# Re-tiling the convolution's PSUM accumulators from row halves to column halves, with the matmul loops and the three PSUM readers adjusted to match

A Trainium2 kernel in raw Bass, reviewed for correctness before it was run.

## The reference

~~~python
import numpy as np
import jax
import jax.numpy as jnp
def _softmax(x, axis=-1):
    return jax.nn.softmax(x, axis=axis)
def _gelu(x):
    return jax.nn.gelu(x, approximate=True)
def _silu(x):
    return jax.nn.silu(x)
def _sigmoid(x):
    return jax.nn.sigmoid(x)
def _layernorm(x, axis=-1, eps=1e-5):
    m = jnp.mean(x, axis=axis, keepdims=True)
    v = jnp.var(x, axis=axis, keepdims=True)
    return (x - m) / jnp.sqrt(v + eps)
def _scatter_add(tgt, idx, src, axis=0):
    return tgt.at[idx].add(src)
def _segment_sum(src, seg, n):
    return jax.ops.segment_sum(src, seg, n)
kernel_name = 'mk_conv_preact_d1_conv_nchw96_1ca507'
def setup_inputs(seed: int = 0):
    np.random.seed(seed)
    _w = jnp.asarray
    def _rec_inputs():
        import jax
        import jax.numpy as jnp
        _gk = jax.random.key(seed)
        x = -0.0001476 + 0.9999 * jax.random.normal(jax.random.fold_in(_gk, 1), (8, 96, 224, 224), jnp.float32)
        return x
    x = _rec_inputs()
    def _L0_conv_setup():
        import jax, jax.numpy as jnp
        import numpy as np
        WT_LEVELS = 3
        def haar2d(x):
            a = x[:, :, 0::2, 0::2]
            b = x[:, :, 0::2, 1::2]
            c = x[:, :, 1::2, 0::2]
            d = x[:, :, 1::2, 1::2]
            ll = (a + b + c + d) * 0.5
            lh = (a - b + c - d) * 0.5
            hl = (a + b - c - d) * 0.5
            hh = (a - b - c + d) * 0.5
            return jnp.stack([ll, lh, hl, hh], axis=2)
        def ihaar2d(co):
            ll, lh, hl, hh = (co[:, :, 0], co[:, :, 1], co[:, :, 2], co[:, :, 3])
            a = (ll + lh + hl + hh) * 0.5
            b = (ll - lh + hl - hh) * 0.5
            c = (ll + lh - hl - hh) * 0.5
            d = (ll - lh - hl + hh) * 0.5
            B, C, h, w = ll.shape
            top = jnp.stack([a, b], axis=-1).reshape(B, C, h, 2 * w)
            bot = jnp.stack([c, d], axis=-1).reshape(B, C, h, 2 * w)
            return jnp.stack([top, bot], axis=3).reshape(B, C, 2 * h, 2 * w)
        def dwconv(x, w):
            return jax.lax.conv_general_dilated(x, w, (1, 1), 'SAME', dimension_numbers=('NCHW', 'OIHW', 'NCHW'), feature_group_count=x.shape[1])
        key = jax.random.key(seed)
        ks = jax.random.split(key, 5)
        B, C, H, W, K, L = (8, 96, 224, 224, 5, WT_LEVELS)
        x = jax.random.normal(ks[0], (B, C, H, W), jnp.float32)
        base_w = jax.random.normal(ks[1], (C, 1, K, K), jnp.float32) * 0.1
        base_b = jax.random.normal(ks[2], (C,), jnp.float32) * 0.01
        base_scale = jnp.ones((1, C, 1, 1), jnp.float32)
        wconv_w = jax.random.normal(ks[3], (L, 4 * C, 1, K, K), jnp.float32) * 0.1
        wscale = jnp.full((L, 1, 4 * C, 1, 1), 0.1, jnp.float32)
        return {'x': x, 'base_w': base_w, 'base_b': base_b, 'base_scale': base_scale, 'wconv_w': wconv_w, 'wscale': wscale}
    _L0_conv_all = _L0_conv_setup()
    _L0_conv_in = {k: v for k, v in _L0_conv_all.items() if k in ('base_w', 'base_b', 'base_scale', 'wconv_w', 'wscale', )}
    del _L0_conv_all
    return {
        "x": x,
        "L0_conv_base_w": _L0_conv_in["base_w"],
        "L0_conv_base_b": _L0_conv_in["base_b"],
        "L0_conv_base_scale": _L0_conv_in["base_scale"],
        "L0_conv_wconv_w": _L0_conv_in["wconv_w"],
        "L0_conv_wscale": _L0_conv_in["wscale"],
    }
def reference(x, L0_conv_base_w, L0_conv_base_b, L0_conv_base_scale, L0_conv_wconv_w, L0_conv_wscale):
    import jax
    import jax.numpy as jnp
    def _L0_conv_ref(x, base_w, base_b, base_scale, wconv_w, wscale):
        import jax, jax.numpy as jnp
        import numpy as np
        WT_LEVELS = 3
        def haar2d(x):
            a = x[:, :, 0::2, 0::2]
            b = x[:, :, 0::2, 1::2]
            c = x[:, :, 1::2, 0::2]
            d = x[:, :, 1::2, 1::2]
            ll = (a + b + c + d) * 0.5
            lh = (a - b + c - d) * 0.5
            hl = (a + b - c - d) * 0.5
            hh = (a - b - c + d) * 0.5
            return jnp.stack([ll, lh, hl, hh], axis=2)
        def ihaar2d(co):
            ll, lh, hl, hh = (co[:, :, 0], co[:, :, 1], co[:, :, 2], co[:, :, 3])
            a = (ll + lh + hl + hh) * 0.5
            b = (ll - lh + hl - hh) * 0.5
            c = (ll + lh - hl - hh) * 0.5
            d = (ll - lh - hl + hh) * 0.5
            B, C, h, w = ll.shape
            top = jnp.stack([a, b], axis=-1).reshape(B, C, h, 2 * w)
            bot = jnp.stack([c, d], axis=-1).reshape(B, C, h, 2 * w)
            return jnp.stack([top, bot], axis=3).reshape(B, C, 2 * h, 2 * w)
        def dwconv(x, w):
            return jax.lax.conv_general_dilated(x, w, (1, 1), 'SAME', dimension_numbers=('NCHW', 'OIHW', 'NCHW'), feature_group_count=x.shape[1])
        B, C, H, W = x.shape
        cur = x
        level_coeffs = []
        for i in range(WT_LEVELS):
            co = haar2d(cur)
            cur = co[:, :, 0]
            h, w = co.shape[-2:]
            flat = co.reshape(B, C * 4, h, w)
            flat = dwconv(flat, wconv_w[i]) * wscale[i]
            level_coeffs.append(flat.reshape(B, C, 4, h, w))
        next_ll = jnp.zeros_like(level_coeffs[-1][:, :, 0])
        for i in reversed(range(WT_LEVELS)):
            co = level_coeffs[i].at[:, :, 0].add(next_ll)
            next_ll = ihaar2d(co)
        base = dwconv(x, base_w) * base_scale + base_b.reshape(1, C, 1, 1)
        return base + next_ll
    def _gn(v, G=32, eps=1e-5):
        B_, C_, H_, W_ = v.shape
        g = v.reshape(B_, G, C_ // G, H_, W_)
        m = jnp.mean(g, axis=(2, 3, 4), keepdims=True)
        s = jnp.var(g, axis=(2, 3, 4), keepdims=True)
        return ((g - m) / jnp.sqrt(s + eps)).reshape(v.shape)
    def _ln_c(v, eps=1e-6):
        m = jnp.mean(v, axis=1, keepdims=True)
        s = jnp.var(v, axis=1, keepdims=True)
        return (v - m) / jnp.sqrt(s + eps)
    def _ln_t(v, eps=1e-5):
        m = jnp.mean(v, axis=-1, keepdims=True)
        s = jnp.var(v, axis=-1, keepdims=True)
        return (v - m) / jnp.sqrt(s + eps)
    def _to_tokens(v):
        B_, C_, H_, W_ = v.shape
        return v.reshape(B_, C_, H_ * W_).transpose(0, 2, 1)
    def _from_tokens(t, like):
        B_, C_, H_, W_ = like.shape
        return t.transpose(0, 2, 1).reshape(B_, C_, H_, W_)
    x = x + _L0_conv_ref(_gn(x), L0_conv_base_w, L0_conv_base_b, L0_conv_base_scale, L0_conv_wconv_w, L0_conv_wscale)
    return x
_drawn_inputs = setup_inputs
def setup_inputs(seed=0):
    import zlib
    import numpy as np
    out = dict(_drawn_inputs(seed))
    spreads = {'L0_conv_base_scale': (1.0, 0.2), 'L0_conv_wscale': (0.10000000149011612, 0.6)}
    factors = {'L0_conv_base_b': 6.488}
    for name, (base, spread) in spreads.items():
        noise = np.random.default_rng([zlib.crc32(name.encode()), seed]).standard_normal(out[name].shape)
        drawn = base * np.exp(spread * noise) if base else spread * noise
        out[name] = jnp.asarray(drawn.astype(out[name].dtype))
    for name, factor in factors.items():
        out[name] = (out[name] * factor).astype(out[name].dtype)
    return out
~~~

## The kernel before

This version passed the check below.

~~~python
from contextlib import ExitStack
import concourse.bass as bass
from concourse import mybir
def build(nc, x, base_w, base_b, base_scale, wconv_w, wscale, ident_c, avg_c, mask_c, out):
    f32 = mybir.dt.float32
    f16 = mybir.dt.float16
    ALU = mybir.AluOpType
    ACT = mybir.ActivationFunctionType
    B, C, H, W = x.shape
    GC = 3
    G = C // GC
    RC, CC = 8, 16
    KS = 5
    REACH = 4
    WIN_R, WIN_C = RC + 2 * REACH, CC + 2 * REACH
    PATCH = 2 * KS
    PAD_R, PAD_C = RC - 2, CC - 2
    TAB_R, TAB_C = PATCH + 2 * PAD_R, PATCH + 2 * PAD_C
    LV = 3
    S_X, S_W = 4.0, 256.0
    HALVES = 2
    IMG = B // HALVES
    PITCH = 32
    CR = H // RC
    NB = W // CC
    HB = NB // 2
    HC = W // 2
    ROW = RC * W
    UNITS = 6
    SLOTS = 6
    AHEAD = 2
    TURNS = C // SLOTS
    EPS = 1e-5
    CELL = LV * 2 * SLOTS
    Q4 = 4 * HC
    MEAN_UNIT, VAR_UNIT = 2, 3
    MEAN_AT, VAR_AT = 508, 510
    ctx = ExitStack()
    with ctx:
        def sb(name, shape, dt=f32):
            return ctx.enter_context(nc.sbuf_tensor(name, shape, dt))
        def sem(name):
            return ctx.enter_context(nc.semaphore(name))
        X = sb("X", [128, SLOTS, HALVES, ROW])
        XN = sb("XN", [128, 2, HALVES, ROW])
        RS = sb("RS", [128, ROW // 2])
        D1 = sb("D1", [128, HALVES, Q4])
        D1p = sb("D1p", [128, 2 * Q4])
        B1 = sb("B1", [128, 2 * Q4])
        RS2 = sb("RS2", [128, Q4])
        D2 = sb("D2", [128, Q4 // 2])
        D2p = sb("D2p", [64, Q4])
        B2 = sb("B2", [128, 4, RC, CC])
        XH = sb("XH", [128, HALVES, NB, 130], f16)
        XL = sb("XL", [128, HALVES, NB, 130], f16)
        XH1 = sb("XH1", [128, HB, 130], f16)
        XL1 = sb("XL1", [128, HB, 130], f16)
        XH2 = sb("XH2", [128, 4, 66], f16)
        XL2 = sb("XL2", [128, 4, 66], f16)
        TL = sb("TL", [128, WIN_R, WIN_C, LV, 2, SLOTS], f16)
        TW = sb("TW", [128, 2, LV, 2, WIN_R, WIN_C], f16)
        N2q = sb("N2q", [64, Q4])
        N2m = sb("N2m", [128, Q4 // 2])
        N1r = sb("N1r", [128, 2 * Q4])
        N1m = sb("N1m", [128, HALVES, Q4])
        ident = sb("ident", [128, 128])
        avg = sb("avg", [128, 128])
        mask = sb("mask", [128, 1])
        bias = sb("bias", [128, C])
        ST = sb("ST", [128, HALVES, GC * 4, 6])
        MV = sb("MV", [128, HALVES, 2])
        GM = sb("GM", [128, HALVES])
        SQ = sb("SQ", [128, 4, HALVES])
        RG = sb("RG", [128, HALVES])
        spare = sb("spare", [128, 1])
        ZT = sb("ZT", [PATCH * PATCH, 4, TURNS, LV, 2, SLOTS], f16)
        O = [[ctx.enter_context(nc.psum_tensor(f"O{p}{b}", [128, 512], f32)) for b in range(2)] for p in range(2)]
        S = [[ctx.enter_context(nc.psum_tensor(f"S{p}{b}", [128, 512], f32)) for b in range(2)] for p in range(2)]
        xn_flat = XN[:, :, :, :].rearrange("p a h n -> p (a h n)")
        off = [0]
        def carve(n):
            off[0] += n
            return xn_flat[0:C, off[0] - n:off[0]]
        WCf, AAf, HHf = carve(LV * 4 * 25), carve(LV * 4 * 25), carve(LV * 4 * 25)
        BWf, WSf, BSf, ZZf = carve(25), carve(LV * 4), carve(1), carve(LV * 4 * PATCH * PATCH)
        zero_n = TURNS * 4 * TAB_R * TAB_C * CELL // 128 // 2
        zeros = xn_flat[:, off[0] + 1:off[0] + 1 + zero_n // 2].bitcast(f16)
        table = nc.dram_tensor("table", [TURNS, 4, TAB_R, TAB_C, CELL], f16, kind="Internal")
        consts_in = sem("consts_in")
        weights_in = sem("weights_in")
        cleared = sem("cleared")
        zeros_ready = sem("zeros_ready")
        pads_clear = sem("pads_clear")
        table_zero = sem("table_zero")
        table_first = sem("table_first")
        table_rest = sem("table_rest")
        chain = sem("chain")
        z_ready = sem("z_ready")
        z_turned = sem("z_turned")
        z_high = sem("z_high")
        z_low = sem("z_low")
        x_in = [sem(f"x_in{s}") for s in range(SLOTS)]
        stored = [sem(f"stored{s}") for s in range(SLOTS)]
        tl_in = sem("tl_in")
        tw_done = sem("tw_done")
        mv_ready = sem("mv_ready")
        vq_ready = sem("vq_ready")
        xn_done = sem("xn_done")
        d1_done = sem("d1_done")
        rs_done = sem("rs_done")
        d1p_in = sem("d1p_in")
        b1_done = sem("b1_done")
        d2_done = sem("d2_done")
        d2p_in = sem("d2p_in")
        b2_done = sem("b2_done")
        turned = sem("turned")
        high = sem("high")
        low = sem("low")
        mm_done = sem("mm_done")
        fin = sem("fin")
        n2q_done = sem("n2q_done")
        rs2_done = sem("rs2_done")
        stat_step = sem("stat_step")
        root_done = sem("root_done")
        var_first = sem("var_first")
        stat_mm = sem("stat_mm")
        n1r_evac = sem("n1r_evac")
        n2m_in = sem("n2m_in")
        n1r_done = sem("n1r_done")
        n1m_in = sem("n1m_in")
        xadd_done = sem("xadd_done")
        block = ctx.enter_context(nc.Block())
        def wait(eng, s, per_channel, i, k, const=0):
            v = i * (per_channel * SLOTS) + (per_channel * k + const)
            if not isinstance(v, int) or v > 0:
                eng.wait_ge(s, v)
        def count(per_channel, i, k, const=0):
            return i * (per_channel * SLOTS) + (per_channel * k + const)
        XDMA = 16 * B
        TLDMA = 16 * RC * 2
        def first_of(i, k):
            return isinstance(i, int) and i == 0 and k == 0
        def past_end(i, k):
            return isinstance(i, int) and i * SLOTS + k >= C
        @block.sync
        def _(sp):
            def held(value):
                return value if isinstance(value, int) else sp.compute_val(value)
            def held_address(elements, size):
                at = held(elements)
                held(at * size)
                return at
            def wait_held(s, value):
                if not isinstance(value, int) or value > 0:
                    sp.wait_ge(s, value)
            def plane(t, b, at):
                return bass.AP(t.tensor, at + b * C * H * W, [[ROW, CR], [1, ROW]])
            def load_x(i, k):
                s = k % SLOTS
                at = held_address((i * SLOTS + k) * (H * W), 4)
                before = held(count(0, 0, 0, (i + k // SLOTS) * XDMA))
                wait_held(stored[s], before)
                for b in range(B):
                    h, bb = b // IMG, b % IMG
                    sp.dma_start(X[PITCH * bb:PITCH * bb + CR, s, h, :], plane(x, b, at)).then_inc(x_in[s], 16)
            def store_x(i, k):
                s = k % SLOTS
                at = held_address((i * SLOTS + k) * (H * W), 4)
                full = held(count(1, i, k, 1))
                wait_held(xadd_done, full)
                for b in range(B):
                    h, bb = b // IMG, b % IMG
                    sp.dma_start(plane(out, b, at), X[PITCH * bb:PITCH * bb + CR, s, h, :]).then_inc(stored[s], 16)
            def load_matrices(i, t, rows=range(RC)):
                corner = PAD_R * TAB_C * CELL
                at = held_address((i + t) * (4 * TAB_R * TAB_C * CELL) + corner, 2)
                packed = held(count(1, i + t, 0))
                wait_held(tw_done, packed)
                for r in rows:
                    for pc in range(2):
                        fixed = ((2 * (r % 2) + pc) * TAB_R - 2 * (r // 2)) * TAB_C * CELL
                        src = bass.AP(table, at + fixed, [[2 * CELL, CC // 2], [TAB_C * CELL, WIN_R],
                                                          [1, WIN_C * CELL]])
                        dst = TL[CC * r + pc:CC * r + CC:2, :, :, :, :, :]
                        sp.dma_start(dst.rearrange("p r c l a s -> p r (c l a s)"), src).then_inc(tl_in, 16)
            def d1_move(i, k):
                v, w = held(count(1, i, k, 1)), held(count(1, i, k))
                wait_held(d1_done, v)
                wait_held(b1_done, w)
                wait_held(d2_done, w)
                for h in range(HALVES):
                    sp.dma_start(D1p[64 * h:64 * h + 64, :], D1[:, h, :]).then_inc(d1p_in, 16)
            def d2_move(i, k):
                v, w = held(count(1, i, k, 1)), held(count(1, i, k))
                wait_held(d2_done, v)
                wait_held(b2_done, w)
                sp.dma_start(D2p[:, :], D2[:, :]).then_inc(d2p_in, 16)
            def n2_move(i, k):
                v, w = held(count(1, i, k, 1)), held(count(1, i, k))
                wait_held(n2q_done, v)
                wait_held(n1r_done, w)
                sp.dma_start(N2m[:, :], N2q[:, :]).then_inc(n2m_in, 16)
            def n1_move(i, k):
                v, w = held(count(1, i, k, 1)), held(count(1, i, k))
                wait_held(n1r_done, v)
                wait_held(xadd_done, w)
                for h in range(HALVES):
                    sp.dma_start(N1m[:, h, :], N1r[64 * h:64 * h + 64, :]).then_inc(n1m_in, 16)
            sp.dma_start(WCf.rearrange("c (l n) -> c l n", l=LV),
                         wconv_w.rearrange("l (c s) a b -> c l (s a b)", s=4)).then_inc(weights_in, 16)
            sp.dma_start(BWf, base_w.rearrange("c a b -> c (a b)")).then_inc(weights_in, 16)
            sp.dma_start(WSf.rearrange("c (l n) -> c l n", l=LV),
                         wscale.rearrange("l (c s) -> c l s", s=4)).then_inc(weights_in, 16)
            sp.dma_start(BSf, base_scale.rearrange("(c o) -> c o", o=1)).then_inc(weights_in, 16)
            sp.dma_start(ident[:, :], ident_c).then_inc(consts_in, 16)
            sp.dma_start(avg[:, :], avg_c).then_inc(consts_in, 16)
            sp.dma_start(mask[:, :], mask_c).then_inc(consts_in, 16)
            sp.dma_start(bias[:, :], base_b.partition_broadcast(128)).then_inc(consts_in, 16)
            sp.wait_ge(cleared, 3)
            for k in range(GC):
                load_x(0, k)
            flat = table.ap().rearrange("g q r c n -> (g q r c n)").rearrange("(a p n) -> a p n", a=2, p=128)
            sp.wait_ge(zeros_ready, 1)
            for a in range(2):
                sp.dma_start(flat[a], zeros).then_inc(table_zero, 16)
            load_x(0, GC)
            sp.wait_ge(table_zero, 32)
            sp.wait_ge(z_low, LV)
            def write_table(turns, s):
                for t in turns:
                    for q in range(4):
                        stored_q = 2 * (q // 2) + 1 - q % 2
                        dst = table.ap()[t, stored_q, PAD_R:PAD_R + PATCH, PAD_C:PAD_C + PATCH, :]
                        sp.dma_start(dst, ZT[:, q, t, :, :, :].rearrange("p l a s -> p (l a s)")).then_inc(s, 16)
            write_table([0], table_first)
            sp.wait_ge(table_first, 16 * 4)
            load_matrices(0, 0)
            d1_move(0, 0)
            d2_move(0, 0)
            def turn(i):
                for k in range(SLOTS):
                    if not first_of(i, k):
                        n1_move(i, k - 1)
                    if not past_end(i, k + 4):
                        load_x(i, k + 4)
                    if not past_end(i, k + 1):
                        d1_move(i, k + 1)
                    matrices = k == SLOTS - 2 and not past_end(i + 1, 0)
                    if matrices:
                        sp.wait_ge(table_rest, 16 * 4 * (TURNS - 1))
                        load_matrices(i, 1, range(0, RC // 2))
                    n2_move(i, k)
                    if not past_end(i, k + 1):
                        d2_move(i, k + 1)
                    if matrices:
                        load_matrices(i, 1, range(RC // 2, RC))
                    if not first_of(i, k):
                        store_x(i, k - 1)
                    if isinstance(i, int) and i == 0 and 0 < k < 4:
                        write_table(range(1 + 5 * (k - 1), 1 + 5 * k), table_rest)
            turn(0)
            with sp.Fori(1, TURNS - 1) as i:
                turn(i)
            turn(TURNS - 1)
            n1_move(TURNS, -1)
            store_x(TURNS, -1)
            for s in range(SLOTS):
                sp.wait_ge(stored[s], TURNS * XDMA)
        @block.gpsimd
        def _(pool):
            nc.gpsimd.memset(X[:, 4:6, :, :], 0.0).then_inc(cleared, 1)
            def d1_sum(i, k):
                wait(pool, xn_done, 1, i, k, 1)
                wait(pool, d1p_in, 32, i, k)
                for h in range(HALVES):
                    if h == 0:
                        wait(pool, d1_done, 1, i, k)
                    else:
                        wait(pool, rs_done, 3, i, k, 2)
                    v = XN[:, k % 2, h, :].rearrange("p (jr two c) -> p jr two c", two=2, c=CC)
                    nc.gpsimd.tensor_tensor(RS[:, :].rearrange("p (jr c) -> p jr c", c=CC), v[:, :, 0, :],
                                            v[:, :, 1, :], ALU.add).then_inc(rs_done, 1)
                    wait(pool, rs_done, 3, i, k, 2 * h + 1)
                    t = RS[:, :].rearrange("p (j r q two) -> p r j q two", j=NB, r=4, two=2)
                    o = D1[:, h, :].rearrange("p (r j q) -> p r j q", r=4, q=CC // 2)[:, :, :, ::-1]
                    nc.gpsimd.tensor_tensor(o, t[:, :, :, :, 0], t[:, :, :, :, 1],
                                            ALU.add).then_inc(d1_done if h else rs_done, 1)
            def d2_sum(i, k):
                wait(pool, d1p_in, 32, i, k, 32)
                wait(pool, d2p_in, 16, i, k)
                v = D1p[:, :].rearrange("p (r two c) -> p r two c", two=2, c=HC)
                nc.gpsimd.tensor_tensor(RS2[:, :].rearrange("p (r c) -> p r c", r=4), v[:, :, 0, :], v[:, :, 1, :],
                                        ALU.add).then_inc(rs2_done, 1)
                wait(pool, rs2_done, 1, i, k, 1)
                t = RS2[:, :].rearrange("p (n two) -> p n two", two=2)
                nc.gpsimd.tensor_tensor(D2[:, :], t[:, :, 0], t[:, :, 1], ALU.add).then_inc(d2_done, 1)
            def up(v, cols):
                return v.rearrange("p (r c o) -> p r c o", r=4, o=1).to_broadcast([128, 4, cols, 2])
            def n1_add(i, k):
                wait(pool, n2m_in, 16, i, k, 16)
                wait(pool, n1r_evac, 1, i, k, 1)
                v = N1r[:, :].rearrange("p (r two c d) -> p r two c d", two=2, c=HC // 2, d=2)
                for a in range(2):
                    op = nc.gpsimd.tensor_tensor(v[:, :, a, :, :], v[:, :, a, :, :], up(N2m[:, :], HC // 2), ALU.add)
                op.then_inc(n1r_done, 1)
            def x_add(i, k):
                wait(pool, n1m_in, 32, i, k, 32)
                wait(pool, fin, 4, i, k, 4)
                for h in range(HALVES):
                    v = X[:, k % SLOTS, h, :].rearrange("p (r two c d) -> p r two c d", two=2, c=HC, d=2)
                    for a in range(2):
                        op = nc.gpsimd.tensor_tensor(v[:, :, a, :, :], v[:, :, a, :, :], up(N1m[:, h, :], HC), ALU.add)
                op.then_inc(xadd_done, 1)
            d1_sum(0, 0)
            d2_sum(0, 0)
            def turn(i):
                for k in range(SLOTS):
                    if not first_of(i, k):
                        n1_add(i, k - 1)
                    if not past_end(i, k + 1):
                        d1_sum(i, k + 1)
                    if not first_of(i, k):
                        x_add(i, k - 1)
                    if not past_end(i, k + 1):
                        d2_sum(i, k + 1)
            turn(0)
            with pool.Fori(1, TURNS - 1) as i:
                turn(i)
            turn(TURNS - 1)
            n1_add(TURNS, -1)
            x_add(TURNS, -1)
        def split_dst(u, hi):
            if u < 4:
                h, c = u // 2, u % 2
                return (XH if hi else XL)[:, h, HB * c:HB * c + HB, 1:129]
            if u == 4:
                return (XH2 if hi else XL2)[:, :, 1:65]
            return (XH1 if hi else XL1)[:, :, 1:129]
        def banks(u):
            return [(0, 2), (2, 4)] if u == 4 else [(0, 4), (4, 7)]
        def rows_of(u):
            return 64 if u == 4 else 128
        def split_wait(eng, u, i, k):
            last = (2, 2, 4, 4, 5, 6)[u] - UNITS
            wait(eng, mm_done, UNITS, i, k, last)
        @block.scalar
        def _(act):
            nc.scalar.memzero(X[:, 2:4, :, :]).then_inc(cleared, 1)
            for lv in range(LV):
                act.wait_ge(z_turned, lv + 1)
                src = S[lv // 2][lv % 2][0:PATCH * PATCH, 0:4 * C].rearrange("p (t s) -> p t s", s=SLOTS)
                dst = ZT[:, :, :, lv, 0, :].rearrange("p q t s -> p (q t) s")
                nc.scalar.activation(dst, src, ACT.Copy).then_inc(z_high, 1)
            def high_part(i, k, u):
                split_wait(act, u, i, k)
                for b, (j0, j1) in enumerate(banks(u)):
                    wait(act, turned, 2 * UNITS, i, k, 2 * u + b + 1)
                    src = S[u % 2][b][:, 0:(j1 - j0) * 128].rearrange("p (j m) -> p j m", m=128)[:, :, 0:rows_of(u)]
                    nc.scalar.activation(split_dst(u, True)[:, j0:j1, :], src, ACT.Copy).then_inc(high, 1)
            def pack(i, k, lv):
                if lv == 0:
                    act.wait_ge(tl_in, (i + k // SLOTS + 1) * TLDMA)
                    wait(act, mm_done, UNITS, i, k - 1)
                src = TL[:, :, :, lv, :, k % SLOTS].rearrange("p r c a -> p a (r c)")
                dst = TW[:, k % 2, lv, :, :, :].rearrange("p a r c -> p a (r c)")
                op = nc.scalar.activation(dst, src, ACT.Copy)
                if lv == LV - 1:
                    op.then_inc(tw_done, 1)
            def b1_copy(i, k):
                wait(act, d1p_in, 32, i, k, 32)
                wait(act, turned, 2 * UNITS, i, k - 1, 2 * UNITS)
                src = D1p[:, :].rearrange("p (r j c) -> p r j c", r=RC, c=CC)
                dst = B1[:, :].rearrange("p (j r c) -> p r j c", r=RC, c=CC)[:, :, :, ::-1]
                nc.scalar.activation(dst, src, ACT.Copy).then_inc(b1_done, 1)
            def b2_copy(i, k):
                wait(act, d2p_in, 16, i, k, 16)
                wait(act, turned, 2 * UNITS, i, k - 1, 2 * UNITS - 2)
                v = D2p[:, :].rearrange("p (r c) -> p r c", r=RC)
                src = v[:, :, 0:48].rearrange("p r (j c) -> p r j c", c=CC)
                dst = B2[0:64, 0:3, :, :].rearrange("p j r c -> p r j c")[:, :, :, ::-1]
                nc.scalar.activation(dst, src, ACT.Copy)
                nc.scalar.activation(B2[0:64, 3, :, 8:16][:, :, ::-1], v[:, :, 48:56], ACT.Copy).then_inc(b2_done, 1)
            def n2_evac(i, k):
                wait(act, mm_done, UNITS, i, k, 5)
                wait(act, n2m_in, 16, i, k)
                for b in range(2):
                    op = nc.scalar.activation(N2q[:, b * 224:b * 224 + 224], O[0][b][0:64, 0:224], ACT.Copy,
                                              scale=0.25 / (4 * S_X * S_W))
                op.then_inc(n2q_done, 1)
            def n1_evac(i, k):
                wait(act, mm_done, UNITS, i, k, 6)
                wait(act, n1m_in, 32, i, k)
                for b in range(2):
                    op = nc.scalar.activation(N1r[:, b * Q4:b * Q4 + Q4], O[1][b][:, 0:Q4], ACT.Identity,
                                              scale=0.5 / (2 * S_X * S_W), bias=bias[:, bass.ds(i * SLOTS + k, 1)])
                op.then_inc(n1r_evac, 1)
            def root():
                nc.scalar.activation(SQ[:, 1, :], SQ[:, 0, :], ACT.Sqrt).then_inc(root_done, 1)
            act.wait_ge(var_first, 1)
            root()
            act.wait_ge(pads_clear, 7)
            act.wait_ge(consts_in, 64)
            for u in range(AHEAD):
                high_part(0, 0, u)
            for lv in range(LV):
                pack(0, 0, lv)
            def turn(i):
                for k in range(SLOTS):
                    for u in range(UNITS):
                        v = u + AHEAD
                        if not past_end(i, k + v // UNITS):
                            high_part(i, k + v // UNITS, v % UNITS)
                        if v == VAR_UNIT and k % GC == GC - 1 and not past_end(i, k + 1):
                            wait(act, low, 2 * UNITS, i, k, 2 * v + 2)
                            root()
                        if k < SLOTS - 1 and u < LV:
                            pack(i, k + 1, u)
                        if k == SLOTS - 1 and u >= UNITS - LV and not past_end(i, k + 1):
                            pack(i, k + 1, u - (UNITS - LV))
                        if u == 0:
                            b2_copy(i, k)
                        if u == 1:
                            b1_copy(i, k)
                        if u == 4:
                            n2_evac(i, k)
                    n1_evac(i, k)
            turn(0)
            with act.Fori(1, TURNS - 1) as i:
                turn(i)
            turn(TURNS - 1)
        @block.vector
        def _(dve):
            links = [0]
            def link(op):
                links[0] += 1
                op.then_inc(chain, 1)
                dve.wait_ge(chain, links[0])
            nc.vector.memset(X[:, 0:2, :, :], 0.0).then_inc(cleared, 1)
            nc.vector.memset(zeros, 0.0).then_inc(zeros_ready, 1)
            for t in (XH, XL):
                nc.vector.memset(t[:, :, :, :], 0.0).then_inc(pads_clear, 1)
            for t in (XH1, XL1, XH2, XL2):
                nc.vector.memset(t[:, :, :], 0.0).then_inc(pads_clear, 1)
            nc.vector.memset(B2[:, :, :, :], 0.0).then_inc(pads_clear, 1)
            dve.wait_ge(weights_in, 64)
            WC = WCf.rearrange("c (ls n) -> c ls n", n=25)
            link(nc.vector.tensor_tensor(WC, WC, WSf.rearrange("c (ls o) -> c ls o", o=1)
                                         .to_broadcast([C, LV * 4, 25]), ALU.mult))
            W4 = WCf.rearrange("c (lp two n) -> c lp two n", two=2, n=25)
            A4 = AAf.rearrange("c (lp two n) -> c lp two n", two=2, n=25)
            link(nc.vector.tensor_tensor(A4[:, :, 0, :], W4[:, :, 0, :], W4[:, :, 1, :], ALU.add))
            link(nc.vector.tensor_tensor(A4[:, :, 1, :], W4[:, :, 0, :], W4[:, :, 1, :], ALU.subtract))
            A2 = AAf.rearrange("c (l two n) -> c l two n", l=LV, two=2)
            H2 = HHf.rearrange("c (l two n) -> c l two n", l=LV, two=2)
            link(nc.vector.tensor_tensor(H2[:, :, 0, :], A2[:, :, 0, :], A2[:, :, 1, :], ALU.add))
            link(nc.vector.tensor_tensor(H2[:, :, 1, :], A2[:, :, 0, :], A2[:, :, 1, :], ALU.subtract))
            HV = HHf.rearrange("c (l x a b) -> c l x a b", l=LV, x=4, a=KS)
            Z = ZZf.rearrange("c (l q a b) -> c l q a b", l=LV, q=4, a=PATCH)
            for q in range(4):
                for o in range(4):
                    link(nc.vector.tensor_scalar(Z[:, :, q, o // 2::2, o % 2::2], HV[:, :, q ^ o, :, :],
                                                 0.25 * S_W, None, ALU.mult))
            BW = BWf.rearrange("c (a b) -> c a b", a=KS)
            link(nc.vector.tensor_scalar(BWf, BWf, BSf, S_W, ALU.mult, ALU.mult))
            for q in range(4):
                t = Z[:, 0, q, q // 2 + 2:q // 2 + 2 + KS, q % 2 + 2:q % 2 + 2 + KS]
                op = nc.vector.tensor_tensor(t, t, BW, ALU.add)
                if q == 3:
                    op.then_inc(z_ready, 1)
                else:
                    link(op)
            for lv in range(LV):
                dve.wait_ge(z_high, lv + 1)
                src = S[lv // 2][lv % 2][0:PATCH * PATCH, 0:4 * C].rearrange("p (t s) -> p t s", s=SLOTS)
                z = ZT[:, :, :, lv, :, :].rearrange("p q t a s -> p (q t) a s")
                nc.vector.tensor_tensor(z[:, :, 1, :], src, z[:, :, 0, :], ALU.subtract).then_inc(z_low, 1)
            def chan_stats(i, k, h):
                dve.wait_ge(x_in[k % SLOTS], (i + k // SLOTS + 1) * XDMA)
                for c in range(4):
                    op = nc.vector.bn_stats(ST[:, h, 4 * (k % GC) + c, :], X[:, k % SLOTS, h, c * Q4:(c + 1) * Q4])
                return op
            STEPS = 8
            def step(op, i, gk, n):
                op.then_inc(stat_step, 1)
                dve.wait_ge(stat_step, i * (2 * STEPS) + (gk * STEPS + n))
            def stats_mean(last, i, gk):
                step(last, i, gk, 1)
                nc.vector.memset(spare[:, :], 0.0)
                for h in range(HALVES):
                    op = nc.vector.bn_aggr(MV[:, h, :], ST[:, h, :, :].rearrange("p a b -> p (a b)"))
                op.then_inc(mv_ready, 1)
            def take_mean(bank):
                return nc.vector.tensor_copy(GM[:, :], bank[:, MEAN_AT:MEAN_AT + HALVES])
            def stats_var(i, gk):
                step(nc.vector.tensor_tensor(SQ[:, 0, :], MV[:, :, 0], GM[:, :], ALU.subtract), i, gk, 2)
                step(nc.vector.tensor_tensor(SQ[:, 1, :], SQ[:, 0, :], SQ[:, 0, :], ALU.mult), i, gk, 3)
                nc.vector.tensor_tensor(SQ[:, 2, :], SQ[:, 1, :], MV[:, :, 1], ALU.add).then_inc(vq_ready, 1)
            def take_var(bank):
                return nc.vector.tensor_scalar(SQ[:, 0, :], bank[:, VAR_AT:VAR_AT + HALVES], EPS, None, ALU.add)
            def stats_scale(i, gk):
                dve.wait_ge(root_done, i * 2 + (gk + 1))
                step(nc.vector.reciprocal(SQ[:, 1, :], SQ[:, 1, :]), i, gk, 4)
                step(nc.vector.tensor_tensor(SQ[:, 3, :], SQ[:, 1, :], SQ[:, 1, :], ALU.mult), i, gk, 5)
                step(nc.vector.tensor_tensor(SQ[:, 3, :], SQ[:, 3, :], SQ[:, 0, :], ALU.mult), i, gk, 6)
                step(nc.vector.tensor_scalar(SQ[:, 3, :], SQ[:, 3, :], -0.5, 1.5, ALU.mult, ALU.add), i, gk, 7)
                step(nc.vector.scalar_tensor_tensor(RG[:, :], SQ[:, 1, :], mask[:, 0:1], SQ[:, 3, :], ALU.mult,
                                                    ALU.mult), i, gk, 8)
            def normalise(i, k):
                wait(dve, turned, 2 * UNITS, i, k - 2, 8)
                wait(dve, d1_done, 1, i, k - 1)
                for h in range(HALVES):
                    src = X[:, k % SLOTS, h, :].rearrange("p (r j c) -> p r j c", r=RC, c=CC)
                    dst = XN[:, k % 2, h, :].rearrange("p (j r c) -> p r j c", r=RC, c=CC)[:, :, :, ::-1]
                    op = nc.vector.tensor_scalar(dst, src, GM[:, h:h + 1], RG[:, h:h + 1], ALU.subtract, ALU.mult)
                op.then_inc(xn_done, 1)
            def low_part(i, k, u):
                for b, (j0, j1) in enumerate(banks(u)):
                    wait(dve, high, 2 * UNITS, i, k, 2 * u + b + 1)
                    src = S[u % 2][b][:, 0:(j1 - j0) * 128].rearrange("p (j m) -> p j m", m=128)[:, :, 0:rows_of(u)]
                    op = nc.vector.tensor_tensor(split_dst(u, False)[:, j0:j1, :], src,
                                                 split_dst(u, True)[:, j0:j1, :], ALU.subtract)
                    if b == 0:
                        op.then_inc(low, 1)
                return op
            def final(i, k, u):
                wait(dve, mm_done, UNITS, i, k, u + 1)
                h, c = u // 2, u % 2
                for b in range(2):
                    t = X[:, k % SLOTS, h, :].rearrange("p (b r w) -> p b r w", b=2, r=4)[:, b, :, HC * c:HC * c + HC]
                    op = nc.vector.scalar_tensor_tensor(t, O[u % 2][b][:, 0:Q4].rearrange("p (r w) -> p r w", r=4),
                                                        1.0 / (S_X * S_W), t, ALU.mult, ALU.add)
                op.then_inc(fin, 1)
            dve.wait_ge(consts_in, 64)
            for k in range(GC):
                for h in range(HALVES):
                    last = chan_stats(0, k, h)
            stats_mean(last, 0, 0)
            dve.wait_ge(stat_mm, 1)
            link(take_mean(S[1][1]))
            stats_var(0, 0)
            dve.wait_ge(stat_mm, 2)
            take_var(S[1][1]).then_inc(var_first, 1)
            stats_scale(0, 0)
            dve.wait_ge(table_zero, 32)
            normalise(0, 0)
            dve.wait_ge(pads_clear, 7)
            for u in range(AHEAD):
                low_part(0, 0, u).then_inc(low, 1)
            def turn(i):
                for k in range(SLOTS):
                    kk, gk = k % GC, k // GC + 1
                    more = not past_end(i, k - kk + GC)
                    if kk == GC - 1 and more:
                        stats_mean(last_stats, i, gk)
                    if kk < GC - 1:
                        normalise(i, k + 1)
                    for u in range(UNITS):
                        v = u + AHEAD
                        if not past_end(i, k + v // UNITS):
                            last = low_part(i, k + v // UNITS, v % UNITS)
                            if more and kk == GC - 1 and v in (MEAN_UNIT, VAR_UNIT):
                                take = take_mean if v == MEAN_UNIT else take_var
                                take(S[v % 2][1]).then_inc(low, 1)
                                wait(dve, low, 2 * UNITS, i, k, 2 * v + 2)
                                if v == MEAN_UNIT:
                                    stats_var(i, gk)
                                else:
                                    stats_scale(i, gk)
                                    normalise(i, k + 1)
                            else:
                                last.then_inc(low, 1)
                        if more and kk < GC - 1 and u in (1, 3):
                            chan_stats(i, k + GC, u // 2)
                        if more and kk == GC - 2 and u >= UNITS - 2:
                            last_stats = chan_stats(i, k + GC + 1, u - (UNITS - 2))
                        if u < 4:
                            final(i, k, u)
            turn(0)
            with dve.Fori(1, TURNS - 1) as i:
                turn(i)
            turn(TURNS - 1)
        @block.tensor
        def _(pe):
            def average(i, gk, var, bank):
                pe.wait_ge(vq_ready if var else mv_ready, i * 2 + (gk + 1))
                rhs, at = (SQ[:, 2, :], VAR_AT) if var else (MV[:, :, 0], MEAN_AT)
                return nc.tensor.matmul(bank[:, at:at + HALVES], avg[:, :], rhs, start=True, stop=True)
            def transposes(i, k, u, stat=None):
                if u < 4:
                    wait(pe, xn_done, 1, i, k, 1)
                elif u == 4:
                    wait(pe, b2_done, 1, i, k, 1)
                else:
                    wait(pe, b1_done, 1, i, k, 1)
                for b, (j0, j1) in enumerate(banks(u)):
                    wait(pe, low, 2 * UNITS, i, k, 2 * (u - 2) + b + 1)
                    bank = S[u % 2][b]
                    for j in range(j0, j1):
                        if u < 4:
                            src = XN[:, k % 2, u // 2, 128 * (HB * (u % 2) + j):128 * (HB * (u % 2) + j) + 128]
                        elif u == 4:
                            src = B2[:, j, :, :].rearrange("p r c -> p (r c)")
                        else:
                            src = B1[:, 128 * j:128 * j + 128]
                        op = nc.tensor.transpose(bank[:, (j - j0) * 128:(j - j0) * 128 + 128], src, ident[:, :])
                    if b == 1 and stat is not None:
                        op = average(i, stat[0], stat[1], bank)
                    op.then_inc(turned, 1)
            def products(i, k, u):
                if u < 4:
                    lv, width, c0 = 0, HC, HC * (u % 2)
                    hi, lo = XH[:, u // 2, :, :], XL[:, u // 2, :, :]
                    nblk = NB
                    wait(pe, low, 2 * UNITS, i, k, 2 * (u // 2 * 2 + 2))
                elif u == 4:
                    lv, width, c0, nblk, hi, lo = 2, W // 4, 0, 4, XH2, XL2
                    wait(pe, low, 2 * UNITS, i, k, 2 * u + 2)
                else:
                    lv, width, c0, nblk, hi, lo = 1, HC, 0, HB, XH1, XL1
                    wait(pe, low, 2 * UNITS, i, k, 2 * u + 2)
                m = rows_of(u)
                if u == 0:
                    wait(pe, n2q_done, 1, i, k)
                elif u == 1:
                    wait(pe, n1r_evac, 1, i, k)
                else:
                    wait(pe, fin, 4, i, k, u - 1)
                if u == 0:
                    wait(pe, tw_done, 1, i, k, 1)
                begun = [False, False]
                def product(j, part, wp, dy, b, r0, rows):
                    a0 = max(CC * j - REACH, c0)
                    a1 = min(CC * j - REACH + WIN_C, c0 + width)
                    if a1 <= a0:
                        return None
                    w0 = a0 - (CC * j - REACH)
                    lhs = (lo if part else hi)[rows, j, 1 + dy:1 + dy + m]
                    rhs = TW[rows, k % 2, lv, wp, r0:r0 + 4, w0:w0 + a1 - a0]
                    dst = O[u % 2][b][0:m, 0:4 * width].rearrange("p (r w) -> p r w", r=4)[:, :, a0 - c0:a1 - c0]
                    op = nc.tensor.matmul(dst, lhs, rhs, start=not begun[b], stop=True, skip_group_check=True)
                    begun[b] = True
                    return op
                every = slice(0, 128)
                top, bottom = (slice(0, 64), slice(64, 128)) if m == 128 else (every, every)
                op = None
                for j in range(nblk):
                    for part in range(2):
                        for b, r0 in ((0, 4), (1, 8)):
                            for wp in range(2 - part):
                                op = product(j, part, wp, 0, b, r0, every) or op
                for j in range(nblk):
                    for part in range(2):
                        for wp in range(2 - part):
                            op = product(j, part, wp, -1, 0, 12, bottom) or op
                            op = product(j, part, wp, 1, 1, 0, top) or op
                op.then_inc(mm_done, 1)
            pe.wait_ge(consts_in, 64)
            pe.wait_ge(z_ready, 1)
            for lv in range(LV):
                for q in range(4):
                    n = PATCH * PATCH
                    op = nc.tensor.transpose(S[lv // 2][lv % 2][0:n, C * q:C * q + C],
                                             ZZf[:, (4 * lv + q) * n:(4 * lv + q + 1) * n], ident[0:C, 0:C])
                op.then_inc(z_turned, 1)
            average(0, 0, False, S[1][1]).then_inc(stat_mm, 1)
            average(0, 0, True, S[1][1]).then_inc(stat_mm, 1)
            pe.wait_ge(pads_clear, 7)
            pe.wait_ge(z_low, LV)
            for u in range(AHEAD):
                transposes(0, 0, u)
            def turn(i):
                for k in range(SLOTS):
                    kk, gk = k % GC, k // GC + 1
                    more = not past_end(i, k - kk + GC)
                    for u in range(UNITS):
                        v = u + AHEAD
                        if not past_end(i, k + v // UNITS):
                            stat = (gk, v == VAR_UNIT) if more and kk == GC - 1 and v in (MEAN_UNIT, VAR_UNIT) else None
                            transposes(i, k + v // UNITS, v % UNITS, stat)
                        products(i, k, u)
            turn(0)
            with pe.Fori(1, TURNS - 1) as i:
                turn(i)
            turn(TURNS - 1)
def kernel(x, L0_conv_base_w, L0_conv_base_b, L0_conv_base_scale, L0_conv_wconv_w, L0_conv_wscale):
    import numpy as np
    import concourse.bacc as bacc
    from concourse.bass_utils import run_bass_kernel_spmd
    f32 = np.float32
    B, C, H, W = x.shape
    L = L0_conv_wconv_w.shape[0]
    PITCH, CR = 32, H // 8
    row = np.arange(128)
    pixel = row % PITCH < CR
    avg = ((row[:, None] // PITCH == row[None, :] // PITCH) & pixel[:, None] & pixel[None, :]).astype(f32) / f32(CR)
    arrays = {
        "x": np.ascontiguousarray(x),
        "base_w": np.ascontiguousarray(L0_conv_base_w[:, 0, ::-1, ::-1]),
        "base_b": np.ascontiguousarray(L0_conv_base_b),
        "base_scale": np.ascontiguousarray(L0_conv_base_scale).reshape(C),
        "wconv_w": np.ascontiguousarray(L0_conv_wconv_w[:, :, 0, ::-1, ::-1]),
        "wscale": np.ascontiguousarray(L0_conv_wscale).reshape(L, 4 * C),
        "ident": np.eye(128, dtype=f32),
        "avg": avg,
        "mask": (pixel.astype(f32) * f32(4.0)).reshape(128, 1),
    }
    nc = bacc.Bacc("TRN2", target_bir_lowering=False, num_devices=1)
    f = mybir.dt.float32
    args = [nc.dram_tensor(f"in_{n}", a.shape, f, kind="ExternalInput").ap() for n, a in arrays.items()]
    out = nc.dram_tensor("out", (B, C, H, W), f, kind="ExternalOutput").ap()
    build(nc, *args, out)
    return run_bass_kernel_spmd(nc, [{f"in_{n}": a for n, a in arrays.items()}], core_ids=[0]).results[0]["out"]
~~~

## The change

Each unit's product accumulates in two PSUM banks. The change makes a bank hold all 8 rows of a 56-column half instead of 4 rows of a 112-column half, so one centre matmul covers 8 rows and the number of matmuls drops. The coarsest level (unit 4) then fits in a single bank and is evacuated by one activation. The halo products from the block rows above and below are issued in pairs, on opposite row halves of the array and opposite banks, and `n1_evac`, `n2_evac` and `final` read the new layout.

~~~diff
--- before.py
+++ after.py
@@ -382,17 +382,17 @@
                 nc.scalar.activation(B2[0:64, 3, :, 8:16][:, :, ::-1], v[:, :, 48:56], ACT.Copy).then_inc(b2_done, 1)
             def n2_evac(i, k):
                 wait(act, mm_done, UNITS, i, k, 5)
                 wait(act, n2m_in, 16, i, k)
-                for b in range(2):
-                    op = nc.scalar.activation(N2q[:, b * 224:b * 224 + 224], O[0][b][0:64, 0:224], ACT.Copy,
-                                              scale=0.25 / (4 * S_X * S_W))
-                op.then_inc(n2q_done, 1)
+                nc.scalar.activation(N2q[:, :], O[0][0][0:64, 0:Q4], ACT.Copy,
+                                     scale=0.25 / (4 * S_X * S_W)).then_inc(n2q_done, 1)
             def n1_evac(i, k):
                 wait(act, mm_done, UNITS, i, k, 6)
                 wait(act, n1m_in, 32, i, k)
                 for b in range(2):
-                    op = nc.scalar.activation(N1r[:, b * Q4:b * Q4 + Q4], O[1][b][:, 0:Q4], ACT.Identity,
+                    dst = N1r[:, :].rearrange("p (r b w) -> p b r w", r=RC, b=2)[:, b, :, :]
+                    src = O[1][b][:, 0:Q4].rearrange("p (r w) -> p r w", r=RC)
+                    op = nc.scalar.activation(dst, src, ACT.Identity,
                                               scale=0.5 / (2 * S_X * S_W), bias=bias[:, bass.ds(i * SLOTS + k, 1)])
                 op.then_inc(n1r_evac, 1)
             def root():
                 nc.scalar.activation(SQ[:, 1, :], SQ[:, 0, :], ACT.Sqrt).then_inc(root_done, 1)
@@ -525,10 +525,11 @@
             def final(i, k, u):
                 wait(dve, mm_done, UNITS, i, k, u + 1)
                 h, c = u // 2, u % 2
                 for b in range(2):
-                    t = X[:, k % SLOTS, h, :].rearrange("p (b r w) -> p b r w", b=2, r=4)[:, b, :, HC * c:HC * c + HC]
-                    op = nc.vector.scalar_tensor_tensor(t, O[u % 2][b][:, 0:Q4].rearrange("p (r w) -> p r w", r=4),
+                    at = HC * c + HC // 2 * b
+                    t = X[:, k % SLOTS, h, :].rearrange("p (r w) -> p r w", r=RC)[:, :, at:at + HC // 2]
+                    op = nc.vector.scalar_tensor_tensor(t, O[u % 2][b][:, 0:Q4].rearrange("p (r w) -> p r w", r=RC),
                                                         1.0 / (S_X * S_W), t, ALU.mult, ALU.add)
                 op.then_inc(fin, 1)
             dve.wait_ge(consts_in, 64)
             for k in range(GC):
@@ -626,34 +627,45 @@
                 else:
                     wait(pe, fin, 4, i, k, u - 1)
                 if u == 0:
                     wait(pe, tw_done, 1, i, k, 1)
+                wide = HC // 2
                 begun = [False, False]
-                def product(j, part, wp, dy, b, r0, rows):
-                    a0 = max(CC * j - REACH, c0)
-                    a1 = min(CC * j - REACH + WIN_C, c0 + width)
-                    if a1 <= a0:
-                        return None
+                def product(b, j, part, wp, dy, rows):
+                    b0 = c0 + wide * b
+                    a0 = max(CC * j - REACH, b0)
+                    a1 = min(CC * j - REACH + WIN_C, b0 + wide)
                     w0 = a0 - (CC * j - REACH)
+                    o0, o1 = {0: (0, RC), -1: (0, REACH), 1: (RC - REACH, RC)}[dy]
+                    r0 = o0 + REACH - RC * dy
                     lhs = (lo if part else hi)[rows, j, 1 + dy:1 + dy + m]
-                    rhs = TW[rows, k % 2, lv, wp, r0:r0 + 4, w0:w0 + a1 - a0]
-                    dst = O[u % 2][b][0:m, 0:4 * width].rearrange("p (r w) -> p r w", r=4)[:, :, a0 - c0:a1 - c0]
-                    op = nc.tensor.matmul(dst, lhs, rhs, start=not begun[b], stop=True, skip_group_check=True)
+                    rhs = TW[rows, k % 2, lv, wp, r0:r0 + o1 - o0, w0:w0 + a1 - a0]
+                    dst = O[u % 2][b][0:m, 0:RC * wide].rearrange("p (r w) -> p r w", r=RC)
+                    op = nc.tensor.matmul(dst[:, o0:o1, a0 - b0:a1 - b0], lhs, rhs, start=not begun[b], stop=True,
+                                          skip_group_check=True)
                     begun[b] = True
                     return op
+                def blocks(b):
+                    b0 = c0 + wide * b
+                    return [j for j in range(nblk) if CC * j - REACH < b0 + wide and CC * j - REACH + WIN_C > b0]
+                nbank = width // wide
                 every = slice(0, 128)
                 top, bottom = (slice(0, 64), slice(64, 128)) if m == 128 else (every, every)
-                op = None
                 for j in range(nblk):
                     for part in range(2):
-                        for b, r0 in ((0, 4), (1, 8)):
+                        for b in range(nbank):
+                            if j in blocks(b):
+                                for wp in range(2 - part):
+                                    product(b, j, part, wp, 0, every)
+                for b in range(nbank):
+                    above, below = blocks(b), blocks(nbank - 1 - b)
+                    for n in range(max(len(above), len(below))):
+                        for part in range(2):
                             for wp in range(2 - part):
-                                op = product(j, part, wp, 0, b, r0, every) or op
-                for j in range(nblk):
-                    for part in range(2):
-                        for wp in range(2 - part):
-                            op = product(j, part, wp, -1, 0, 12, bottom) or op
-                            op = product(j, part, wp, 1, 1, 0, top) or op
+                                if n < len(above):
+                                    op = product(b, above[n], part, wp, -1, bottom)
+                                if n < len(below):
+                                    op = product(nbank - 1 - b, below[n], part, wp, 1, top)
                 op.then_inc(mm_done, 1)
             pe.wait_ge(consts_in, 64)
             pe.wait_ge(z_ready, 1)
             for lv in range(LV):
~~~

## The check

The check is the build for the chip, then a run in the instruction-level simulator with its race detector on. The run must end, and the outputs must be finite and agree with the reference within bounds. The ways it can end:

A. it passes
B. a data race: two accesses to the same memory (SBUF, PSUM or DRAM) that nothing orders, a PSUM bank conflict among them
C. a semaphore race: a wait that different increments can meet, or an increment or clear that is not ordered with a wait and can change what the wait sees
D. deadlock or hang: instructions wait on each other for ever, whether the build finds the cycle, the simulator stops, or the run times out
E. NaN or inf turns up in an output or on the way
F. wrong values: finite, but they differ from the reference by more than the check allows
G. a read of memory that was never written or still holds another tile's data, or an access out of bounds
H. the build refuses the kernel: no space, an operand or instruction that the hardware rules do not allow, or a check of the builder such as low-precision accumulation
I. the chip stops the program with an error

## The review, before the run

**Window arithmetic.** `r0 = o0 + REACH - RC * dy` gives 4 for dy=0 (window rows 4..12), 12 for dy=-1 into output rows 0..4, and 0 for dy=1 into output rows 4..8. The old code used r0 = 4 and 8 for the centre, 12 and 0 for the halos, so the rows agree. Columns use `w0 = a0 - (CC * j - REACH)` as before, with clipping now at `b0` and `b0 + wide`.

**Block lists.**
- Units 0 and 2: bank 0 takes j=0..3, bank 1 takes j=3..7.
- Units 1 and 3: bank 0 takes j=6..10, bank 1 takes j=10..13.
- Unit 5: bank 0 takes 0..3, bank 1 takes 3..6.
- Unit 4: one bank, j=0..3.

The filter in `blocks` is exactly a1 > a0, so no matmul is empty. The windows cover all 56 columns of each bank. The largest output is 8×24 = 192 columns, and 8×56 = 448 fits a bank.

**Written-bits.** `start=not begun[b]` fires on the first dy=0 product of each bank, over all m partitions. Every later product adds or overwrites by element. The dy=0 pass covers every element before any halo product. Unit 4 starts only partitions 0..63 of `O[0][0]` and only those are read. The stats columns 508 and 510 live in `S`, not `O`.

**Readers.**
- `final` reads bank b as (8,56) into X columns 112c+56b, which matches b0.
- `n1_evac` writes `"p (r b w) -> p b r w"`, giving 8×112 rows in `N1r`, the layout `n1_add` expects.
- `n2_evac` reads 448 contiguous values, already 8×56.

**Bank reuse.** Unit 4 no longer writes `O[0][1]`, so that bank passes from unit 2 to unit 0 of the next channel. Its reader is `final(k,2)`. The tensor engine still executes `wait(pe, fin, 4, i, k, u - 1)` at u=4, which needs fin ≥ 4k+3, so the read is finished. `O[0][0]` is covered by `n2q_done`. `O[1]` is covered by `fin` at units 3 and 5 and by `n1r_evac` at unit 1.

**Semaphore counts.** Still one mm_done per unit, one fin per `final`, one n2q_done and one n1r_evac per channel. `op` is always the last matmul issued: unit 0 ends with `above[4]` on bank 1, unit 1 with `below[4]` on bank 0. No wait value changed, so no new hang appears.

**Same-engine overlap.** The two `final` ops now write interleaved columns of X back to back, and `n1_evac` does the same to `N1r`. The elements are disjoint. The passing version already does this in `n1_add` (rows a=0,1) and in the z_low loop over `ZT`, so interleaving alone was accepted.

**Operand rules.** `final` has one PSUM and one SBUF tensor input. Patterns stay within three free dimensions. f16 matmul operands, f32 PSUM and the K=64 halves at partitions 0 and 64 are unchanged.

**Numerics.** The same terms are summed in fp32 in a different order.

**Least trusted place.** This is the halo loop `above, below = blocks(b), blocks(nbank - 1 - b)`. Before, `bottom` wrote only bank 0 and `top` only bank 1. Now each bank receives both. Within a pair the banks differ.

At the step from b=0 to b=1, units 0, 2 and 5 issue a `top` matmul into bank 1 directly followed by a `bottom` matmul into bank 1. The Trainium skill's page "PSUM — Partial Sum Buffer" says that different row tiles writing one bank and quadrant at once collide on silicon, and that software must keep them apart. This is a real hazard on the chip.

The check is the simulator. Matmuls here share one in-order queue, and accumulation without semaphores between matmuls is already relied on throughout. It would fail only if the race detector treats row tiles as concurrent writers. Nothing in the code shows that it does. Unit 4 uses `every` for both halos and is free of this.

A 0.74, B 0.15, C 0.01, D 0.01, E 0.01, F 0.04, G 0.01, H 0.02, I 0.01

Forecast: A

## The result

The version failed with a data race.

~~~text
PsumBankConflict: PSUM bank conflict (core 0): PE WRITE(O01) and the earlier PE WRITE(O01) both use PSUM bank 1, partitions 0-31, and nothing orders them: the earlier instruction is PE instruction #89 and engine PE is only synchronized with PE instructions through #28. PSUM collision: two Tensor Engine matmuls from different row tiles (stationary operands at SBUF partitions 0 and 64, tiling mode 64x128) write the same PSUM bank quadrant (partitions 0-127 and 0-127) without ordering. The PE array runs different row tiles of one tiling mode concurrently; on trn2 this is NRT error 1004 (PSUM_COLLISION) at 4 or more fp32 columns per matmul and silently wrong sums at 1-2 columns. Order the two with a semaphore wait, or put them on different banks. (neuron-cc's scheduler fences such pairs, in a pass concourse does not run; Tile serializes the accesses to each PSUM bank.)
Prior Instruction I-4435 :  PE Matmult out=[dt.float32@O01_set+276:[[512, 128], [56, 4], [1, 4]]] in=[dt.float16@TW_set:[[4608, 64], [24, 4], [1, 4]], dt.float16@XL_set+912:[[3640, 64], [1, 128]]] start_tensor_calc=False stop_tensor_calc=True tile_size=(64, 128) tile_position=(0, 0) 
Current Instruction I-4436 :  PE Matmult out=[dt.float32@O01_set:[[512, 128], [56, 4], [1, 12]]] in=[dt.float16@TW_set+295212:[[4608, 64], [24, 4], [1, 12]], dt.float16@XH_set+233350:[[3640, 64], [1, 128]]] start_tensor_calc=False stop_tensor_calc=True tile_size=(64, 128) tile_position=(64, 0) 
~~~

## The repair

A later version passed the same check. Against the failing version:

~~~diff
--- before.py
+++ after.py
@@ -117,6 +117,7 @@
         high = sem("high")
         low = sem("low")
         mm_done = sem("mm_done")
+        round_done = sem("round_done")
         fin = sem("fin")
         n2q_done = sem("n2q_done")
         rs2_done = sem("rs2_done")
@@ -650,13 +651,14 @@
                 nbank = width // wide
                 every = slice(0, 128)
                 top, bottom = (slice(0, 64), slice(64, 128)) if m == 128 else (every, every)
-                for j in range(nblk):
-                    for part in range(2):
-                        for b in range(nbank):
-                            if j in blocks(b):
-                                for wp in range(2 - part):
-                                    product(b, j, part, wp, 0, every)
-                for b in range(nbank):
+                def own_cells(js):
+                    for j in js:
+                        for part in range(2):
+                            for b in range(nbank):
+                                if j in blocks(b):
+                                    for wp in range(2 - part):
+                                        product(b, j, part, wp, 0, every)
+                def other_cells(b):
                     above, below = blocks(b), blocks(nbank - 1 - b)
                     for n in range(max(len(above), len(below))):
                         for part in range(2):
@@ -665,6 +667,14 @@
                                     op = product(b, above[n], part, wp, -1, bottom)
                                 if n < len(below):
                                     op = product(nbank - 1 - b, below[n], part, wp, 1, top)
+                    return op
+                for b in range(nbank):
+                    own_cells(range(nblk * b // nbank, nblk * (b + 1) // nbank))
+                    if b == 1:
+                        wait(pe, round_done, UNITS - 1, i, k, min(u, 4) + 1)
+                    op = other_cells(b)
+                    if b < nbank - 1:
+                        op.then_inc(round_done, 1)
                 op.then_inc(mm_done, 1)
             pe.wait_ge(consts_in, 64)
             pe.wait_ge(z_ready, 1)
~~~

## Which parts matter

Each of these was run through the same check:

- only the part of the repair at lines 120 to 120 (from `fin = sem("fin")`) of the failing version: failed with a data race, as before
- only the part of the repair at lines 653 to 659 (from `for j in range(nblk):`) of the failing version: was refused by the build ("AssertionError: I-4347: 2 semaphore updates (z_turned, mm_done) on one instruction; bass accepts 1. The compiler would reject mm_done. Put mm_done on a later instruction. /   line 583, in build: @block.tensor /   line 694, in _: turn(0)")
- the repair without its part at lines 668 to 668 (from `op.then_inc(mm_done, 1)`) of the failing version: was refused by the build ("AssertionError: I-4347: 2 semaphore updates (z_turned, mm_done) on one instruction; bass accepts 1. The compiler would reject mm_done. Put mm_done on a later instruction. /   line 584, in build: @block.tensor /   line 695, in _: turn(0)")

## Why

**The fault.** The halo loop lets matmuls from two row tiles of the PE array write one PSUM bank with nothing ordering them. Outside unit 4, which has one bank and uses `every`, `bottom` operands start at SBUF partition 64 and `top` operands at partition 0, each with K=64. Under `for b in range(nbank):`, the loop sends `product(b, above[n], part, wp, -1, bottom)` to bank b and `product(nbank - 1 - b, below[n], part, wp, 1, top)` to the other bank.
- Pass b=0: bank 0 gets `bottom`, bank 1 gets `top`.
- Pass b=1: bank 1 gets `bottom`, bank 0 gets `top`.

Within a pass each bank has one row tile. Across the two passes each bank has both, and there is no wait between the passes. The earlier kernel sent dy=-1 with `bottom` only to bank 0 and dy=1 with `top` only to bank 1, so it never mixed them.

**The reported pair** is in unit 0 of the first channel.
- The earlier write, `O01_set+276`, is 4·56+52: output row 4, column 52. Its operand `XL_set+912` is 7·130+2: j=7, dy=1. That is the last matmul of pass b=0. There `above` is j=0..3 and `below` is j=3..7, so n=4 has only `top` products.
- The current write starts at `O01_set`. `XH_set+233350` is 64·3640+3·130: partition 64, j=3, dy=-1. That is the first matmul of pass b=1.

The instruction numbers agree, counting only transposes and matmuls. Setup has 12 transposes and 2 averages, and units 0 and 1 add 14 transposes, giving #28. Unit 2 adds 7 transposes (#35), the centre products add 27 (#62) and the b=0 halos add 27 (#89).

The wait on `low` at the head of `products` orders PE behind its own transposes of units 0 and 1, and no later wait before this pair reaches further, hence "through #28".

**The repair.** The cure is the pair `op.then_inc(round_done, 1)` on the last matmul of `other_cells(0)` and `wait(pe, round_done, UNITS - 1, i, k, min(u, 4) + 1)` before `other_cells(1)`. The second pass then starts only after the first has completed, because the increment sits on a matmul and matmuls complete in program order. This is a real ordering, and it does not merely silence the check.

The counts fit. Units 0, 1, 2, 3 and 5 increment once each, so there are five increments per channel. Unit 4 has one bank, so it neither increments nor waits.

Splitting the centre products with `own_cells` puts full-height centre matmuls between the increment and the wait. Its likely purpose is to cover the wait. By reading, it is not what removes the race; a version with only the increment and the wait was not run.

**What the partial runs decide.** The semaphore declaration alone leaves the race in place. The other two runs were refused for a scoping reason. Both lack the part at line 668, so nothing calls `own_cells` or `other_cells` and `products` no longer binds `op`; `op.then_inc(mm_done, 1)` reaches the outer setup transpose that already carries `z_turned`. Those refusals say nothing about the race.

**Not settled.** It is not shown whether the detector would also flag units 1 and 3. There, three `bottom` matmuls into bank 0 stand between the last `top` and the first `bottom` into bank 1, and one matmul stands between the last `bottom` and the first `top` into bank 0. The repair orders those units too.

## On a chip

Yes, if the two matmuls overlap in time. The Trainium skill's page "PSUM — Partial Sum Buffer" reports, as measured, that writes from different row tiles of one tiling mode into one bank and quadrant end in error 1004 at 4 or more fp32 columns, and these two write 16 and 48. No run on a chip is shown for this kernel.

## The review in hindsight

The review found the exact pair. It wrote that "units 0, 2 and 5 issue a `top` matmul into bank 1 directly followed by a `bottom` matmul into bank 1" and called this a real hazard on the chip. It then forecast A, with 0.15 on B.

The step that went wrong was: "Matmuls here share one in-order queue, and accumulation without semaphores between matmuls is already relied on throughout." That precedent does not cover mixed row tiles, as the review's own sentence "Before, `bottom` wrote only bank 0 and `top` only bank 1" shows. In the version that passed, unsynchronised accumulation into a bank used the full array plus at most one row tile: `product(j, part, wp, -1, 0, 12, bottom)` to bank 0 and `product(j, part, wp, 1, 1, 0, top)` to bank 1. The old code therefore gave no evidence that mixing tiles was tolerated. It kept exactly to the rule that the review had just cited.

The other step, "Nothing in the code shows that it does", leaned on the detector leaving out a documented collision, although ending B of the check names "a PSUM bank conflict among them".

Listing only adjacent instructions also understated the reach. Units 1 and 3 carry the same unordered mix, with one matmul between on bank 0 and three on bank 1.

## What to carry to other kernels

When a change re-tiles PSUM outputs, list for every bank which row tiles (stationary operands at partition 0, 32, 64 or 96) write it between two waits that order PE behind its own earlier matmuls. Two row tiles of one tiling mode on one bank and quadrant need between them a wait that shows the earlier matmul complete or an explicit drain of PE, or different banks; a wait on an unrelated semaphore does not order them, and PE program order does not count either. Accumulation that passes without semaphores is a precedent only for the same mix of tiles. A documented hardware collision should be weighed as something that a race detector checks.
